# A change to a kernel

A Trainium2 kernel in Tile for eight cores. Each change is traced through the code before it is run; then its result is given, and at the end why.

## The inputs

From the reference program:

~~~python
kernel_name = 'mk_sandwich_d1_jaxref_r4_3aec03'
~~~

The reference program's inputs, by name, type and shape, before any split over the cores:

~~~text
L0_attn_x: bfloat16 [8, 512, 512]
L0_attn_W_DKV: bfloat16 [512, 128]
L0_attn_b_DKV: bfloat16 [128]
L0_attn_W_DQ: bfloat16 [512, 128]
L0_attn_b_DQ: bfloat16 [128]
L0_attn_W_UK: bfloat16 [128, 512]
L0_attn_b_UK: bfloat16 [512]
L0_attn_W_UV: bfloat16 [128, 512]
L0_attn_b_UV: bfloat16 [512]
L0_attn_W_UQ: bfloat16 [128, 512]
L0_attn_b_UQ: bfloat16 [512]
L0_attn_W_KR: bfloat16 [512, 32]
L0_attn_b_KR: bfloat16 [32]
L0_attn_W_QR: bfloat16 [512, 32]
L0_attn_b_QR: bfloat16 [32]
L0_attn_W_O: bfloat16 [512, 512]
L0_attn_b_O: bfloat16 [512]
L0_ffn_router_weight: bfloat16 [16, 512]
L0_ffn_e_bias: bfloat16 [16]
L0_ffn_w_up: bfloat16 [16, 512, 256]
L0_ffn_w_down: bfloat16 [16, 256, 512]
L0_ffn_shared_up: bfloat16 [512, 1024]
L0_ffn_shared_down: bfloat16 [1024, 512]
~~~

## The kernel

This version passes the check below.

~~~python
import math
import numpy as np
import concourse.bass as bass
from concourse import mybir
F32 = mybir.dt.float32
BF16 = mybir.dt.bfloat16
I32 = mybir.dt.int32
U32 = mybir.dt.uint32
ACT = mybir.ActivationFunctionType
ALU = mybir.AluOpType
AX = mybir.AxisListType
MESH = ("core_a", "core_b", "hbm")
def input_shard_spec():
    return {"L0_attn_x": (MESH, None, None)}
def _rope_table():
    pos = np.arange(512, dtype=np.float32)[:, None]
    div = np.exp(np.arange(0, 32, 2, dtype=np.float32) * np.float32(-math.log(10000.0) / 32))
    pe = np.zeros((512, 32), dtype=np.float32)
    pe[:, 0::2] = np.sin(pos * div)
    pe[:, 1::2] = np.cos(pos * div)
    return pe
def kernel(tc, ins, outs):
    nc = tc.nc
    out = outs[0]
    g = {k[3:]: v for k, v in ins.items()}
    x = g["attn_x"]
    import ml_dtypes
    ident_np = np.eye(128, dtype=np.float32)
    identf_d = nc.inline_tensor(ident_np, name="identf")
    identb_d = nc.inline_tensor(ident_np.astype(ml_dtypes.bfloat16), name="identb")
    pe_np = np.tile(_rope_table().T, (4, 1)).astype(np.float32)
    pe_np[32:96] = 0.0
    pe_d = nc.inline_tensor(pe_np, name="pet")
    i4 = np.arange(4, dtype=np.float32)
    i16 = np.arange(16, dtype=np.float32)
    iot_d = nc.inline_tensor(np.tile(np.concatenate([i4, i16])[None], (128, 1)).astype(np.float32), name="iotas")
    from contextlib import ExitStack
    es = ExitStack()
    with es:
        W = es.enter_context(tc.sbuf_pool(name="W", bufs=1))
        S = es.enter_context(tc.sbuf_pool(name="S", bufs=1))
        R = es.enter_context(tc.sbuf_pool(name="R", bufs=3))
        PS = es.enter_context(tc.psum_pool(name="PS", bufs=2))
        PA = es.enter_context(tc.psum_pool(name="PA", bufs=4))
        ats = ExitStack()
        A = ats.enter_context(tc.sbuf_pool(name="A", bufs=1))
        Q = ats.enter_context(tc.sbuf_pool(name="Q", bufs=3))
        def big(dt=F32):
            return PS.tile([128, 1024], dt, name="big")
        def acc(dt=F32):
            return PA.tile([128, 512], dt, name="acc")
        nc.scalar.preload_act_table_set("natural_log_exp_and_others")
        xt = S.tile([128, 4, 512], BF16, name="xt")
        xv = x[:, :, :].rearrange("b (t p) d -> p (b t) d", p=128)
        identb = W.tile([128, 128], BF16, name="identb_s")
        nc.gpsimd.dma_start(out=identb[:], in_=identb_d[:, :])
        for t in range(4):
            (nc.sync, nc.scalar)[t % 2].dma_start(out=xt[:, t, :], in_=xv[:, t, :])
        def wload(name, kt, n, eng):
            t = W.tile([128, kt, n], BF16, name="w_" + name)
            eng.dma_start(out=t[:], in_=g[name][:, :].rearrange("(k p) n -> p k n", p=128))
            return t
        wkr0 = wload("attn_W_KR", 4, 32, nc.sync)
        wqr0 = wload("attn_W_QR", 4, 32, nc.sync)
        wdkv = wload("attn_W_DKV", 4, 128, nc.scalar)
        wdq = wload("attn_W_DQ", 4, 128, nc.sync)
        NB = 24
        bias_rows = A.tile([NB, 128], BF16, name="bias_rows")
        nc.vector.memset(bias_rows[:], 0.0)
        for r0, nm in ((20, "attn_b_DKV"), (21, "attn_b_DQ")):
            nc.gpsimd.dma_start(out=bias_rows[r0:r0 + 1, :], in_=g[nm][:].unsqueeze(0))
        for r0, nm in ((22, "attn_b_KR"), (23, "attn_b_QR")):
            nc.gpsimd.dma_start(
                out=bias_rows[r0:r0 + 1, :].rearrange("o (j c) -> o j c", c=32),
                in_=g[nm][:].unsqueeze(0).unsqueeze(0).broadcast_to([1, 4, 32]),
            )
        for r0, nm in ((0, "attn_b_UK"), (8, "attn_b_UQ")):
            nc.gpsimd.dma_start(out=bias_rows[r0:r0 + 8, 32:96], in_=g[nm][:].rearrange("(r c) -> r c", c=64))
        nc.gpsimd.dma_start(out=bias_rows[16:20, :], in_=g["attn_b_UV"][:].rearrange("(r c) -> r c", c=128))
        wukp = A.tile([128, 8, 128], BF16, name="wukp")
        wuqp = A.tile([128, 8, 128], BF16, name="wuqp")
        for w_, nm in ((wukp, "attn_W_UK"), (wuqp, "attn_W_UQ")):
            nc.gpsimd.memset(w_[:], 0.0)
            w0 = wload(nm, 1, 512, nc.scalar)
            nc.gpsimd.tensor_copy(w_[:, :, 32:96], w0[:, 0, :].rearrange("p (i c) -> p i c", c=64))
        pet = A.tile([128, 512], F32, name="pet_s")
        nc.sync.dma_start(out=pet[:], in_=pe_d[:, :])
        wuv = wload("attn_W_UV", 1, 512, nc.sync)
        wo = wload("attn_W_O", 4, 512, nc.sync)
        bo = W.tile([1, 512], BF16, name="bo")
        nc.gpsimd.dma_start(out=bo[:], in_=g["attn_b_O"][:].unsqueeze(0))
        rw = W.tile([16, 512], BF16, name="rw")
        nc.gpsimd.dma_start(out=rw[:], in_=g["ffn_router_weight"][:, :])
        eb = W.tile([128, 16], BF16, name="eb")
        nc.gpsimd.dma_start(out=eb[:], in_=g["ffn_e_bias"][:].unsqueeze(0).broadcast_to([128, 16]))
        iot = W.tile([128, 20], F32, name="iot")
        nc.gpsimd.dma_start(out=iot[:], in_=iot_d[:, :])
        identf = W.tile([128, 128], F32, name="identf_s")
        nc.gpsimd.dma_start(out=identf[:], in_=identf_d[:, :])
        wsu = wload("ffn_shared_up", 4, 1024, nc.sync)
        wsd = wload("ffn_shared_down", 8, 512, nc.sync)
        wdn = W.tile([128, 16, 2, 512], BF16, name="wdn")
        for e in range(16):
            nc.sync.dma_start(out=wdn[:, e], in_=g["ffn_w_down"][e, :, :].rearrange("(k p) h -> p k h", p=128))
        ones_row = W.tile([1, 128], BF16, name="ones_row")
        nc.vector.memset(ones_row[:], 1.0)
        onesf = W.tile([128, 128], F32, name="onesf")
        nc.vector.memset(onesf[:], 1.0)
        epsT = W.tile([128, 1], F32, name="epsT")
        nc.vector.memset(epsT[:], 1e-5)
        wkr = A.tile([128, 4, 4, 32], BF16, name="wkr")
        wqr = A.tile([128, 4, 4, 32], BF16, name="wqr")
        nc.vector.tensor_copy(wkr[:], wkr0[:].unsqueeze(2).broadcast_to([128, 4, 4, 32]))
        nc.vector.tensor_copy(wqr[:], wqr0[:].unsqueeze(2).broadcast_to([128, 4, 4, 32]))
        def ln_coef(mv, n, tag):
            rs = R.tile([128, n], F32, name="rs" + tag)
            nc.scalar.activation(rs[:], mv[:, :, 1], ACT.Ln, bias=epsT[:], scale=1.0)
            nc.scalar.activation(rs[:], rs[:], ACT.Exp, scale=-0.5)
            nm = R.tile([128, n], F32, name="nm" + tag)
            nc.vector.scalar_tensor_tensor(nm[:], mv[:, :, 0], -1.0, rs[:], ALU.mult, ALU.mult)
            return rs, nm
        def stats(mv, i, src, tag):
            st = R.tile([128, 6], F32, name="st" + tag)
            nc.vector.bn_stats(st[:], src)
            nc.vector.bn_aggr(mv[:, i, :], st[:])
        xnT = A.tile([128, 4, 512], BF16, name="xnT")
        for t in range(4):
            mv = R.tile([128, 1, 2], F32, name="mva")
            stats(mv, 0, xt[:, t, :], "a")
            rs, nm = ln_coef(mv, 1, "a")
            xn = Q.tile([128, 512], BF16, name="xn")
            nc.vector.tensor_scalar(xn[:], xt[:, t, :], rs[:], nm[:], ALU.mult, ALU.add)
            pt = acc(BF16)
            for k in range(4):
                nc.tensor.transpose(pt[:, 128 * k:128 * k + 128], xn[:, 128 * k:128 * k + 128], identb[:])
            nc.scalar.copy(xnT[:, :, 128 * t:128 * t + 128], pt[:].rearrange("p (k c) -> p k c", k=4))
        pb = acc()
        nc.tensor.matmul(pb[:, 0:NB], lhsT=bias_rows[:], rhs=identb[0:NB, 0:NB], start=True, stop=True)
        bcol = W.tile([128, NB], F32, name="bcol")
        nc.vector.tensor_copy(bcol[:], pb[:, 0:NB])
        kr = A.tile([128, 512], BF16, name="kr")
        qr = A.tile([128, 512], BF16, name="qr")
        kS = A.tile([128, 8, 512], BF16, name="kS")
        qS = A.tile([128, 8, 512], BF16, name="qS")
        for w, dst, bi in ((wkr, kr, 22), (wqr, qr, 23)):
            p = acc()
            for k in range(4):
                nc.tensor.matmul(p[:], lhsT=w[:, k].rearrange("p j c -> p (j c)"), rhs=xnT[:, k, :], start=(k == 0), stop=(k == 3))
            nc.vector.scalar_tensor_tensor(dst[:], p[:], bcol[:, bi:bi + 1], pet[:], ALU.add, ALU.mult)
        ckv = A.tile([128, 512], BF16, name="ckv")
        cq = A.tile([128, 512], BF16, name="cq")
        for w, dst, bi in ((wdkv, ckv, 20), (wdq, cq, 21)):
            p = acc()
            for k in range(4):
                nc.tensor.matmul(p[:], lhsT=w[:, k, :], rhs=xnT[:, k, :], start=(k == 0), stop=(k == 3))
            nc.scalar.activation(dst[:], p[:], ACT.Identity, bias=bcol[:, bi:bi + 1])
        def kq(pi):
            for w, src, dst, b0, rp in ((wukp, ckv, kS, 0, kr), (wuqp, cq, qS, 8, qr)):
                p = acc()
                nc.tensor.matmul(p[:], lhsT=w[:, pi, :], rhs=src[:], start=True, stop=True)
                nc.vector.scalar_tensor_tensor(dst[:, pi, :], p[:], bcol[:, b0 + pi:b0 + pi + 1], rp[:], ALU.add, ALU.add)
        vA = [A.tile([128, 16, 33], BF16, name=f"v{i}") for i in range(4)]
        def vproj(kt):
            p = acc()
            nc.tensor.matmul(p[:], lhsT=ckv[:, 128 * kt:128 * kt + 128], rhs=wuv[:, 0, :], start=True, stop=True)
            nc.vector.tensor_copy(vA[kt][:, :, 0:32], p[:].rearrange("p (h c) -> p h c", c=32))
            nc.vector.memset(vA[kt][:, :, 32:33], 1.0)
        isq = 1.0 / math.sqrt(32.0)
        ctxT = [A.tile([128, 512], BF16, name=f"ctx{i}") for i in range(4)]
        rall = S.tile([128, 64], F32, name="rall")
        def finish_ctx(av, hg, half):
            a3 = av[:, 0:264].rearrange("p (q c) -> p q c", c=33)
            rc = rall[:, 32 * half + 8 * hg:32 * half + 8 * hg + 8]
            nc.vector.reciprocal(rc, a3[:, :, 32])
            cn = Q.tile([128, 2, 128], BF16, name="cn")
            nc.vector.tensor_tensor(
                cn[:].rearrange("p q (h c) -> p (q h) c", c=32), a3[:, :, 0:32],
                rc.unsqueeze(2).broadcast_to([128, 8, 32]), ALU.mult)
            yield
            pt = acc(BF16)
            for q in range(2):
                nc.tensor.transpose(pt[:, 128 * q:128 * q + 128], cn[:, q, :], identb[:])
            nc.vector.tensor_scalar(ctxT[hg][:, 256 * half:256 * half + 256], pt[:, 0:256], bcol[:, 16 + hg:17 + hg], None, ALU.add)
        def scores(i):
            half, pi, kp = i // 16, (i % 16) // 2, i % 2
            sc = big()
            for kk in range(2):
                kt = 2 * kp + kk
                for j in range(2):
                    nc.tensor.matmul(
                        sc[:, 512 * j + 256 * kk:512 * j + 256 * kk + 256],
                        lhsT=kS[64 * j:64 * j + 64, pi, 128 * kt:128 * kt + 128],
                        rhs=qS[64 * j:64 * j + 64, pi, 256 * half:256 * half + 256],
                        start=True, stop=True, tile_position=(64 * j, 0))
            P = Q.tile([128, 1024], BF16, name="P")
            nc.scalar.activation(P[:], sc[:], ACT.Exp, scale=isq)
            return P
        def values(i, P, av):
            pi, kp = (i % 16) // 2, i % 2
            hg, pr_ = pi // 2, pi % 2
            for kk in range(2):
                kt = 2 * kp + kk
                for j in range(2):
                    hl = 2 * pr_ + j
                    for q in range(2):
                        c0 = 33 * (4 * q + hl)
                        b0 = 512 * j + 256 * kk + 128 * q
                        nc.tensor.matmul(
                            av[:, c0:c0 + 33], lhsT=P[:, b0:b0 + 128], rhs=vA[kt][:, 4 * hg + hl, :],
                            start=(pr_ == 0 and kt == 0 and j == 0 and q == 0),
                            stop=(pr_ == 1 and kt == 3 and j == 1 and q == 1))
        def attn_max(hg, half):
            av = acc()
            for hl in range(4):
                pi, j = 2 * hg + hl // 2, hl % 2
                for q in range(2):
                    t = 2 * half + q
                    sc = acc()
                    nc.tensor.matmul(sc[:], lhsT=qS[64 * j:64 * j + 64, pi, 128 * t:128 * t + 128],
                                     rhs=kS[64 * j:64 * j + 64, pi, :], start=True, stop=True, tile_position=(64 * j, 0))
                    nb = Q.tile([128, 1], F32, name="nb")
                    nc.vector.tensor_reduce(nb[:], sc[:], AX.X, ALU.max)
                    nc.vector.tensor_scalar(nb[:], nb[:], -isq, None, ALU.mult)
                    P = Q.tile([128, 512], BF16, name="Pm")
                    nc.scalar.activation(P[:], sc[:], ACT.Exp, scale=isq, bias=nb[:])
                    pt = acc(BF16)
                    for kt in range(4):
                        nc.tensor.transpose(pt[:, 128 * kt:128 * kt + 128], P[:, 128 * kt:128 * kt + 128], identb[:])
                    PT = Q.tile([128, 512], BF16, name="PT")
                    nc.vector.tensor_copy(PT[:], pt[:])
                    c0 = 33 * (4 * q + hl)
                    for kt in range(4):
                        nc.tensor.matmul(av[:, c0:c0 + 33], lhsT=PT[:, 128 * kt:128 * kt + 128], rhs=vA[kt][:, 4 * hg + hl, :],
                                         start=(hl == 0 and q == 0 and kt == 0), stop=(hl == 3 and q == 1 and kt == 3))
            for _ in finish_ctx(av, hg, half):
                pass
        zr = S.tile([128, 4, 512], F32, name="zr")
        nmz = S.tile([128, 4], F32, name="nmz")
        xnTb = S.tile([128, 4, 512], BF16, name="xnTb")
        cw = S.tile([128, 4, 16], F32, name="cw")
        rwT = W.tile([128, 4, 16], F32, name="rwT")
        def router_weights():
            pr = acc()
            for k in range(4):
                nc.tensor.matmul(pr[:, 16 * k:16 * k + 16], lhsT=rw[:, 128 * k:128 * k + 128], rhs=identb[0:16, 0:16], start=True, stop=True)
            nc.vector.tensor_copy(rwT[:].rearrange("p k e -> p (k e)"), pr[:, 0:64])
        def post_attn(half):
            t0 = 2 * half
            mv = R.tile([128, 2, 2], F32, name="mvb")
            ps = []
            for i in range(2):
                t = t0 + i
                p = acc()
                for k in range(4):
                    nc.tensor.matmul(p[:], lhsT=ctxT[k][:, 128 * t:128 * t + 128], rhs=wo[:, k, :], start=(k == 0), stop=False)
                nc.tensor.matmul(p[:], lhsT=ones_row[:], rhs=bo[:], start=False, stop=True)
                stats(mv, i, p[:], "b")
                ps.append(p)
                yield
            rs, nm = ln_coef(mv, 2, "b")
            nc.vector.tensor_copy(nmz[:, t0:t0 + 2], nm[:])
            yield
            mv = R.tile([128, 2, 2], F32, name="mvc")
            for i in range(2):
                t = t0 + i
                nc.vector.scalar_tensor_tensor(zr[:, t, :], ps[i][:], rs[:, i:i + 1], xt[:, t, :], ALU.mult, ALU.add)
                stats(mv, i, zr[:, t, :], "c")
            yield
            rs, nm = ln_coef(mv, 2, "c")
            yield
            xnTfs = []
            for i in range(2):
                t = t0 + i
                xn2 = R.tile([128, 512], F32, name="xn2")
                nc.vector.tensor_scalar(xn2[:], zr[:, t, :], rs[:, i:i + 1], nm[:, i:i + 1], ALU.mult, ALU.add)
                pt = acc()
                for k in range(4):
                    nc.tensor.transpose(pt[:, 128 * k:128 * k + 128], xn2[:, 128 * k:128 * k + 128], identf[:])
                xnTf = R.tile([128, 4, 128], F32, name="xnTf")
                yield
                if half == 0:
                    nc.vector.tensor_copy(xnTf[:].rearrange("p k c -> p (k c)"), pt[:])
                    nc.gpsimd.tensor_copy(xnTb[:, :, 128 * t:128 * t + 128], xnTf[:])
                else:
                    nc.scalar.copy(xnTf[:].rearrange("p k c -> p (k c)"), pt[:])
                    nc.gpsimd.tensor_copy(xnTb[:, :, 128 * t:128 * t + 128], xnTf[:])
                xnTfs.append(xnTf)
                yield
            pl = acc()
            for i, xnTf in enumerate(xnTfs):
                for k in range(4):
                    nc.tensor.matmul(pl[:, 16 * i:16 * i + 16], lhsT=xnTf[:, k, :], rhs=rwT[:, k, :], start=(i == 0 and k == 0), stop=(i == 1 and k == 3))
            en = R.tile([128, 2, 16], F32, name="en")
            sg = R.tile([128, 2, 16], F32, name="sg")
            nc.scalar.activation(en[:].rearrange("p i e -> p (i e)"), pl[:, 0:32], ACT.Exp, scale=-1.0)
            yield
            nc.vector.tensor_scalar(en[:], en[:], 1.0, None, ALU.add)
            nc.vector.reciprocal(sg[:], en[:])
            sb = R.tile([128, 8, 4], F32, name="sb")
            nc.vector.tensor_tensor(sb[:].rearrange("p (i g) e -> p i (g e)", i=2), sg[:], eb[:].unsqueeze(1).broadcast_to([128, 2, 16]), ALU.add)
            s6 = R.tile([128, 8, 6], F32, name="s6")
            nc.vector.tensor_tensor(s6[:, :, 0:3], sb[:, :, 0:3], sb[:, :, 1:4], ALU.add)
            nc.vector.tensor_tensor(s6[:, :, 3:5], sb[:, :, 0:2], sb[:, :, 2:4], ALU.add)
            nc.vector.tensor_tensor(s6[:, :, 5:6], sb[:, :, 0:1], sb[:, :, 3:4], ALU.add)
            gs = R.tile([128, 2, 8], F32, name="gs")
            nc.vector.memset(gs[:, :, 4:8], -1e30)
            nc.vector.tensor_reduce(gs[:, :, 0:4], s6[:].rearrange("p (i g) c -> p i g c", i=2), AX.X, ALU.max)
            gi = R.tile([128, 2, 8], U32, name="gi")
            ei = R.tile([128, 2, 8], U32, name="ei")
            gx = R.tile([128, 2, 8], F32, name="gx")
            gm = R.tile([128, 2, 4], F32, name="gm")
            g2 = R.tile([128, 2, 4], F32, name="g2")
            ms = R.tile([128, 2, 16], F32, name="ms")
            em = R.tile([128, 2, 16], F32, name="em")
            e2 = R.tile([128, 2, 16], F32, name="e2")
            def top2(vals, idx, io, n, hot, hot2):
                for i in range(2):
                    nc.vector.max(gx[:, i, :], vals[:, i, :])
                    nc.vector.max_index(idx[:, i, :], gx[:, i, :], vals[:, i, :])
                idf = R.tile([128, 2, 2], F32, name="idf")
                nc.vector.tensor_copy(idf[:], idx[:, :, 0:2])
                iob = io.unsqueeze(1).broadcast_to([128, 2, n])
                nc.vector.tensor_tensor(hot[:], iob, idf[:, :, 0:1].broadcast_to([128, 2, n]), ALU.is_equal)
                nc.vector.tensor_tensor(hot2[:], iob, idf[:, :, 1:2].broadcast_to([128, 2, n]), ALU.is_equal)
                nc.vector.tensor_tensor(hot[:], hot[:], hot2[:], ALU.add)
            top2(gs, gi, iot[:, 0:4], 4, gm, g2)
            nc.vector.tensor_tensor(ms[:].rearrange("p i (g e) -> p (i g) e", e=4), sb[:],
                                    gm[:].rearrange("p i g -> p (i g)").unsqueeze(2).broadcast_to([128, 8, 4]), ALU.mult)
            top2(ms, ei, iot[:, 4:20], 16, em, e2)
            wg = R.tile([128, 2, 16], F32, name="wg")
            nc.vector.tensor_tensor(wg[:], em[:], sg[:], ALU.mult)
            ws = R.tile([128, 2], F32, name="ws")
            nc.vector.tensor_reduce(ws[:], wg[:], AX.X, ALU.add)
            nc.vector.tensor_scalar(ws[:], ws[:], 1e-20, None, ALU.add)
            nc.vector.reciprocal(ws[:], ws[:])
            nc.vector.tensor_tensor(cw[:, t0:t0 + 2, :], wg[:], ws[:].unsqueeze(2).broadcast_to([128, 2, 16]), ALU.mult)
        kq(0)
        kq(1)
        vproj(0)
        fillers = []
        Ps = {0: scores(0), 1: scores(1)}
        for i in range(32):
            half, pi, kp = i // 16, (i % 16) // 2, i % 2
            if pi % 2 == 0 and kp == 0:
                av = acc()
            if i == 0:
                for kt in range(1, 4):
                    vproj(kt)
                router_weights()
            values(i, Ps.pop(i), av)
            if i + 2 < 32:
                Ps[i + 2] = scores(i + 2)
            if half == 0 and kp == 0 and pi + 2 < 8:
                kq(pi + 2)
            for f in list(fillers):
                if next(f, 0) is None:
                    break
                fillers.remove(f)
            if pi % 2 == 1 and kp == 1:
                f = finish_ctx(av, pi // 2, half)
                next(f)
                fillers.insert(0, f)
                if pi == 7:
                    fillers.append(post_attn(half))
        for f in fillers:
            for _ in f:
                pass
        okr = R.tile([128, 64], F32, name="okr")
        okc = R.tile([128, 1], F32, name="okc")
        nc.vector.tensor_scalar(okr[:], rall[:], 1e-30, None, ALU.is_ge)
        nc.vector.scalar_tensor_tensor(okr[:], rall[:], 1e20, okr[:], ALU.is_le, ALU.mult, accum_out=okc[:])
        pf = acc()
        nc.tensor.matmul(pf[0:1, 0:1], lhsT=okc[:], rhs=onesf[:, 0:1], start=True, stop=True)
        flag = S.tile([1, 1], I32, name="flag")
        nc.vector.tensor_scalar(flag[:], pf[0:1, 0:1], 8191.5, None, ALU.is_lt)
        rv = nc.values_load(flag[:], min_val=0, max_val=1)
        with tc.If(rv != 0, preferred_fallthrough_block=False):
            for half in range(2):
                for hg in range(4):
                    attn_max(hg, half)
                for _ in post_attn(half):
                    pass
        ats.close()
        WU = es.enter_context(tc.sbuf_pool(name="WU", bufs=4))
        cwT = S.tile([16, 512], F32, name="cwT")
        for t in range(4):
            pc = acc()
            nc.tensor.transpose(pc[0:16, 0:128], cw[:, t, :], identf[:])
            nc.vector.tensor_copy(cwT[:, 128 * t:128 * t + 128], pc[0:16, 0:128])
        ash = S.tile([128, 8, 512], BF16, name="ash")
        for m in range(4):
            p = big()
            for mm in range(2):
                for k in range(4):
                    c0 = 128 * (2 * m + mm)
                    nc.tensor.matmul(p[:, 512 * mm:512 * mm + 512], lhsT=wsu[:, k, c0:c0 + 128], rhs=xnTb[:, k, :], start=(k == 0), stop=(k == 3))
            r = R.tile([128, 1024], BF16, name="r")
            nc.scalar.activation(r[:], p[:], ACT.Relu)
            nc.vector.tensor_tensor(ash[:, 2 * m:2 * m + 2, :].rearrange("p m n -> p (m n)"), r[:], r[:], ALU.mult)
        M = es.enter_context(tc.sbuf_pool(name="M", bufs=1))
        aex = M.tile([128, 16, 2, 512], BF16, name="aex")
        for e in range(16):
            wup = WU.tile([128, 4, 256], BF16, name="wup")
            nc.sync.dma_start(out=wup[:], in_=g["ffn_w_up"][e, :, :].rearrange("(k p) i -> p k i", p=128))
            pcb = acc()
            nc.tensor.matmul(pcb[:], lhsT=identf[0:16, e:e + 1].broadcast_to([16, 128]), rhs=cwT[:], start=True, stop=True)
            cb = R.tile([128, 512], BF16, name="cb")
            nc.any.tensor_copy(cb[:], pcb[:])
            p = big()
            for mm in range(2):
                for k in range(4):
                    nc.tensor.matmul(p[:, 512 * mm:512 * mm + 512], lhsT=wup[:, k, 128 * mm:128 * mm + 128], rhs=xnTb[:, k, :], start=(k == 0), stop=(k == 3))
            r = R.tile([128, 1024], BF16, name="r")
            nc.scalar.activation(r[:], p[:], ACT.Relu)
            rcb = R.tile([128, 2, 512], BF16, name="rcb")
            nc.vector.tensor_tensor(rcb[:], r[:].rearrange("p (m n) -> p m n", m=2), cb[:].unsqueeze(1).broadcast_to([128, 2, 512]), ALU.mult)
            nc.vector.tensor_tensor(aex[:, e], rcb[:], r[:].rearrange("p (m n) -> p m n", m=2), ALU.mult)
        EV = es.enter_context(tc.sbuf_pool(name="EV", bufs=1))
        ov = out[:, :, :].rearrange("r (t p) d -> t p r d", p=128)
        for t in range(4):
            ts = slice(128 * t, 128 * t + 128)
            p = acc()
            for m in range(8):
                nc.tensor.matmul(p[:], lhsT=ash[:, m, ts], rhs=wsd[:, m, :], start=(m == 0), stop=False)
            for e in range(16):
                for mm in range(2):
                    nc.tensor.matmul(p[:], lhsT=aex[:, e, mm, ts], rhs=wdn[:, e, mm, :], start=False, stop=(e == 15 and mm == 1))
            mv = R.tile([128, 1, 2], F32, name="mvd")
            stats(mv, 0, p[:], "d")
            rs, nm = ln_coef(mv, 1, "d")
            nc.vector.tensor_tensor(nm[:], nm[:], nmz[:, t:t + 1], ALU.add)
            tmp = R.tile([128, 512], F32, name="tmp")
            nc.scalar.activation(tmp[:], p[:], ACT.Identity, bias=nm[:], scale=rs[:])
            yo = S.tile([128, 512], BF16, name=f"yo{t}")
            nc.vector.tensor_tensor(yo[:], tmp[:], zr[:, t, :], ALU.add)
            every = EV.tile([128, 8, 512], BF16, name="every")
            with tc.collective(replica_groups=[list(range(8))], shared_outs=[every[:]], sems=1) as cc:
                (recv,) = cc.sems
                inc = cc.remote_dma_broadcast_einops(every[:], yo[:], remote_sem=recv, repeat="R p f -> S p R f")
                cc.wait_inc(recv, inc, acquire=[every[:]])
            nc.sync.dma_start(out=ov[t], in_=every[:])
~~~

## The check

Each version is built for the chip and then run in the instruction-level simulator with its race detector on. The run must end, and the outputs must be finite and agree with the reference within bounds. A version can fail by a data race, a semaphore race, a deadlock, NaN or inf, wrong values, a read of memory that it has not written, or a refusal by the build. The simulator fills memory that was never written with NaN and refuses most reads of bytes that still belong to an earlier tile. Tile gives a tile its slot at its first write; tiles of one tag take their slots in the order in which the code first writes them, while other ready work may be reordered; a deadlock over slots is found when the kernel is built.

## Change 1, to the kernel above

~~~diff
--- before.py
+++ after.py
@@ -4,6 +4,7 @@
 from concourse import mybir
 F32 = mybir.dt.float32
 BF16 = mybir.dt.bfloat16
+F16 = mybir.dt.float16
 I32 = mybir.dt.int32
 U32 = mybir.dt.uint32
 ACT = mybir.ActivationFunctionType
@@ -31,15 +32,18 @@
     pe_np = np.tile(_rope_table().T, (4, 1)).astype(np.float32)
     pe_np[32:96] = 0.0
     pe_d = nc.inline_tensor(pe_np, name="pet")
-    i4 = np.arange(4, dtype=np.float32)
     i16 = np.arange(16, dtype=np.float32)
-    iot_d = nc.inline_tensor(np.tile(np.concatenate([i4, i16])[None], (128, 1)).astype(np.float32), name="iotas")
+    consts = np.concatenate([i16[:4], i16, 32 * i16 + 1, 480 - 32 * i16, np.ones(16)])
+    iot_d = nc.inline_tensor(np.tile(consts[None], (128, 1)).astype(np.float32), name="iotas")
+    slot_d = nc.inline_tensor(np.tile(np.arange(1, 1025)[None], (128, 1)).astype(np.float16), name="slots")
+    tri_d = nc.inline_tensor(np.triu(np.ones((128, 128)), 1).astype(ml_dtypes.bfloat16), name="tri")
     from contextlib import ExitStack
     es = ExitStack()
     with es:
         W = es.enter_context(tc.sbuf_pool(name="W", bufs=1))
         S = es.enter_context(tc.sbuf_pool(name="S", bufs=1))
-        R = es.enter_context(tc.sbuf_pool(name="R", bufs=3))
+        R = es.enter_context(tc.sbuf_pool(name="R", bufs=2))
+        R1 = es.enter_context(tc.sbuf_pool(name="R1", bufs=1))
         PS = es.enter_context(tc.psum_pool(name="PS", bufs=2))
         PA = es.enter_context(tc.psum_pool(name="PA", bufs=4))
         ats = ExitStack()
@@ -56,14 +60,14 @@
         nc.gpsimd.dma_start(out=identb[:], in_=identb_d[:, :])
         for t in range(4):
             (nc.sync, nc.scalar)[t % 2].dma_start(out=xt[:, t, :], in_=xv[:, t, :])
-        def wload(name, kt, n, eng):
-            t = W.tile([128, kt, n], BF16, name="w_" + name)
+        def wload(name, kt, n, eng, pool=None):
+            t = (pool or W).tile([128, kt, n], BF16, name="w_" + name)
             eng.dma_start(out=t[:], in_=g[name][:, :].rearrange("(k p) n -> p k n", p=128))
             return t
-        wkr0 = wload("attn_W_KR", 4, 32, nc.sync)
-        wqr0 = wload("attn_W_QR", 4, 32, nc.sync)
-        wdkv = wload("attn_W_DKV", 4, 128, nc.scalar)
-        wdq = wload("attn_W_DQ", 4, 128, nc.sync)
+        wkr0 = wload("attn_W_KR", 4, 32, nc.sync, A)
+        wqr0 = wload("attn_W_QR", 4, 32, nc.sync, A)
+        wdkv = wload("attn_W_DKV", 4, 128, nc.scalar, A)
+        wdq = wload("attn_W_DQ", 4, 128, nc.sync, A)
         NB = 24
         bias_rows = A.tile([NB, 128], BF16, name="bias_rows")
         nc.vector.memset(bias_rows[:], 0.0)
@@ -81,29 +85,36 @@
         wuqp = A.tile([128, 8, 128], BF16, name="wuqp")
         for w_, nm in ((wukp, "attn_W_UK"), (wuqp, "attn_W_UQ")):
             nc.gpsimd.memset(w_[:], 0.0)
-            w0 = wload(nm, 1, 512, nc.scalar)
+            w0 = wload(nm, 1, 512, nc.scalar, A)
             nc.gpsimd.tensor_copy(w_[:, :, 32:96], w0[:, 0, :].rearrange("p (i c) -> p i c", c=64))
         pet = A.tile([128, 512], F32, name="pet_s")
         nc.sync.dma_start(out=pet[:], in_=pe_d[:, :])
-        wuv = wload("attn_W_UV", 1, 512, nc.sync)
+        wuv = wload("attn_W_UV", 1, 512, nc.sync, A)
         wo = wload("attn_W_O", 4, 512, nc.sync)
         bo = W.tile([1, 512], BF16, name="bo")
         nc.gpsimd.dma_start(out=bo[:], in_=g["attn_b_O"][:].unsqueeze(0))
-        rw = W.tile([16, 512], BF16, name="rw")
+        rw = A.tile([16, 512], BF16, name="rw")
         nc.gpsimd.dma_start(out=rw[:], in_=g["ffn_router_weight"][:, :])
         eb = W.tile([128, 16], BF16, name="eb")
         nc.gpsimd.dma_start(out=eb[:], in_=g["ffn_e_bias"][:].unsqueeze(0).broadcast_to([128, 16]))
-        iot = W.tile([128, 20], F32, name="iot")
+        iot = W.tile([128, 68], F32, name="iot")
         nc.gpsimd.dma_start(out=iot[:], in_=iot_d[:, :])
+        slots = W.tile([128, 1024], F16, name="slots")
+        nc.gpsimd.dma_start(out=slots[:], in_=slot_d[:, :])
+        tri = W.tile([128, 128], BF16, name="tri_s")
+        nc.gpsimd.dma_start(out=tri[:], in_=tri_d[:, :])
         identf = W.tile([128, 128], F32, name="identf_s")
         nc.gpsimd.dma_start(out=identf[:], in_=identf_d[:, :])
         wsu = wload("ffn_shared_up", 4, 1024, nc.sync)
         wsd = wload("ffn_shared_down", 8, 512, nc.sync)
-        wdn = W.tile([128, 16, 2, 512], BF16, name="wdn")
+        wall = W.tile([128, 16, 2048], BF16, name="wall")
         for e in range(16):
-            nc.sync.dma_start(out=wdn[:, e], in_=g["ffn_w_down"][e, :, :].rearrange("(k p) h -> p k h", p=128))
+            nc.sync.dma_start(out=wall[:, e, 0:1024].rearrange("p (k i) -> p k i", k=4), in_=g["ffn_w_up"][e, :, :].rearrange("(k p) i -> p k i", p=128))
+            nc.sync.dma_start(out=wall[:, e, 1024:2048].rearrange("p (k h) -> p k h", k=2), in_=g["ffn_w_down"][e, :, :].rearrange("(k p) h -> p k h", p=128))
         ones_row = W.tile([1, 128], BF16, name="ones_row")
         nc.vector.memset(ones_row[:], 1.0)
+        onesb = W.tile([128, 128], BF16, name="onesb")
+        nc.vector.memset(onesb[:], 1.0)
         onesf = W.tile([128, 128], F32, name="onesf")
         nc.vector.memset(onesf[:], 1.0)
         epsT = W.tile([128, 1], F32, name="epsT")
@@ -166,7 +177,7 @@
             nc.vector.tensor_copy(vA[kt][:, :, 0:32], p[:].rearrange("p (h c) -> p h c", c=32))
             nc.vector.memset(vA[kt][:, :, 32:33], 1.0)
         isq = 1.0 / math.sqrt(32.0)
-        ctxT = [A.tile([128, 512], BF16, name=f"ctx{i}") for i in range(4)]
+        ctxT = [S.tile([128, 512], BF16, name=f"ctx{i}") for i in range(4)]
         rall = S.tile([128, 64], F32, name="rall")
         def finish_ctx(av, hg, half):
             a3 = av[:, 0:264].rearrange("p (q c) -> p q c", c=33)
@@ -221,12 +232,12 @@
                     nb = Q.tile([128, 1], F32, name="nb")
                     nc.vector.tensor_reduce(nb[:], sc[:], AX.X, ALU.max)
                     nc.vector.tensor_scalar(nb[:], nb[:], -isq, None, ALU.mult)
-                    P = Q.tile([128, 512], BF16, name="Pm")
-                    nc.scalar.activation(P[:], sc[:], ACT.Exp, scale=isq, bias=nb[:])
+                    P = Q.tile([128, 1024], BF16, name="P")
+                    nc.scalar.activation(P[:, 0:512], sc[:], ACT.Exp, scale=isq, bias=nb[:])
                     pt = acc(BF16)
                     for kt in range(4):
                         nc.tensor.transpose(pt[:, 128 * kt:128 * kt + 128], P[:, 128 * kt:128 * kt + 128], identb[:])
-                    PT = Q.tile([128, 512], BF16, name="PT")
+                    PT = Q.tile([128, 512], BF16, name="xn")
                     nc.vector.tensor_copy(PT[:], pt[:])
                     c0 = 33 * (4 * q + hl)
                     for kt in range(4):
@@ -237,7 +248,11 @@
         zr = S.tile([128, 4, 512], F32, name="zr")
         nmz = S.tile([128, 4], F32, name="nmz")
         xnTb = S.tile([128, 4, 512], BF16, name="xnTb")
-        cw = S.tile([128, 4, 16], F32, name="cw")
+        xn2b = S.tile([128, 4, 512], BF16, name="xn2b")
+        D = [S.tile([128, 2, 1024], BF16, name=f"D{i}") for i in range(2)]
+        s8 = [S.tile([128, 2, 8], F32, name=f"s8{i}") for i in range(2)]
+        w12 = [S.tile([128, 2, 2], F32, name=f"w12{i}") for i in range(2)]
+        ecs = [S.tile([1, 16], I32, name=f"ecs{i}") for i in range(2)]
         rwT = W.tile([128, 4, 16], F32, name="rwT")
         def router_weights():
             pr = acc()
@@ -273,6 +288,7 @@
                 t = t0 + i
                 xn2 = R.tile([128, 512], F32, name="xn2")
                 nc.vector.tensor_scalar(xn2[:], zr[:, t, :], rs[:, i:i + 1], nm[:, i:i + 1], ALU.mult, ALU.add)
+                nc.gpsimd.tensor_copy(xn2b[:, t, :], xn2[:])
                 pt = acc()
                 for k in range(4):
                     nc.tensor.transpose(pt[:, 128 * k:128 * k + 128], xn2[:, 128 * k:128 * k + 128], identf[:])
@@ -333,7 +349,57 @@
             nc.vector.tensor_reduce(ws[:], wg[:], AX.X, ALU.add)
             nc.vector.tensor_scalar(ws[:], ws[:], 1e-20, None, ALU.add)
             nc.vector.reciprocal(ws[:], ws[:])
-            nc.vector.tensor_tensor(cw[:, t0:t0 + 2, :], wg[:], ws[:].unsqueeze(2).broadcast_to([128, 2, 16]), ALU.mult)
+            cwr = R.tile([128, 2, 16], F32, name="cwr")
+            nc.vector.tensor_tensor(cwr[:], wg[:], ws[:].unsqueeze(2).broadcast_to([128, 2, 16]), ALU.mult)
+            nc.vector.tensor_scalar(cwr[:], cwr[:], 1e-18, None, ALU.max)
+            nc.scalar.activation(cwr[:], cwr[:], ACT.Ln)
+            nc.scalar.activation(cwr[:], cwr[:], ACT.Exp, scale=0.5)
+            yield
+            emb = R.tile([128, 2, 16], BF16, name="emb")
+            nc.vector.tensor_copy(emb[:], em[:])
+            pd = acc()
+            nc.tensor.matmul(pd[:, 32:48], lhsT=onesb[:], rhs=emb[:, 0, :], start=True, stop=False)
+            nc.tensor.matmul(pd[:, 32:48], lhsT=onesb[:], rhs=emb[:, 1, :], start=False, stop=False)
+            nc.tensor.matmul(pd[:, 0:16], lhsT=tri[:], rhs=emb[:, 0, :], start=False, stop=False)
+            nc.tensor.matmul(pd[:, 16:32], lhsT=tri[:], rhs=emb[:, 1, :], start=False, stop=False)
+            nc.tensor.matmul(pd[:, 16:32], lhsT=onesb[:], rhs=emb[:, 0, :], start=False, stop=True)
+            pos = R.tile([128, 2, 16], F32, name="pos")
+            nc.vector.tensor_copy(pos[:].rearrange("p i e -> p (i e)"), pd[:, 0:32])
+            nn = R.tile([128, 16], F32, name="nn")
+            nc.vector.tensor_scalar(nn[:], pd[:, 32:48], 1.0 / 32, -0.515625, ALU.mult, ALU.add)
+            nc.vector.tensor_scalar(nn[:], nn[:], 12582912.0, None, ALU.add)
+            nc.vector.tensor_scalar(nn[:], nn[:], 12582912.0, 0.0, ALU.subtract, ALU.max)
+            oc = R.tile([128, 16], F32, name="oc")
+            nc.vector.tensor_tensor_scan(oc[:], iot[:, 52:68], nn[:], 0.0, ALU.mult, ALU.add)
+            yield
+            dl = R.tile([128, 16], F32, name="dl")
+            nc.vector.tensor_tensor(dl[:], oc[:], nn[:], ALU.subtract)
+            nc.vector.scalar_tensor_tensor(dl[:], dl[:], 32.0, iot[:, 36:52], ALU.mult, ALU.add)
+            gp = R.tile([128, 2, 16], F32, name="gp")
+            nc.vector.scalar_tensor_tensor(gp[:], pos[:], 31.5, dl[:].unsqueeze(1).broadcast_to([128, 2, 16]), ALU.is_ge, ALU.mult)
+            sm = R.tile([128, 2, 16], F32, name="sm")
+            nc.vector.tensor_tensor(sm[:], pos[:], iot[:, 20:36].unsqueeze(1).broadcast_to([128, 2, 16]), ALU.add)
+            nc.vector.tensor_tensor(sm[:], sm[:], gp[:], ALU.add)
+            nc.vector.tensor_tensor(sm[:], sm[:], em[:], ALU.mult)
+            s8h, w12h = s8[half], w12[half]
+            for i in range(2):
+                nc.vector.max(s8h[:, i, :], sm[:, i, :])
+            le = R1.tile([1, 16, 16], F32, name="le")
+            nc.vector.tensor_tensor(le[:], oc[0:1, :].unsqueeze(1).broadcast_to([1, 16, 16]),
+                                    iot[0:1, 4:20].unsqueeze(2).broadcast_to([1, 16, 16]), ALU.is_le)
+            ef = R.tile([1, 16], F32, name="ef")
+            nc.vector.tensor_reduce(ef[:], le[:], AX.X, ALU.add)
+            nc.vector.tensor_scalar(ecs[half][:], ef[:], 15.0, None, ALU.min)
+            yield
+            wq = R.tile([128, 16], F32, name="wq")
+            for i in range(2):
+                for j in range(2):
+                    nc.vector.scalar_tensor_tensor(wq[:], sm[:, i, :], s8h[:, i, j:j + 1], cwr[:, i, :], ALU.is_equal, ALU.mult, accum_out=w12h[:, i, j:j + 1])
+            for i in range(2):
+                D2 = R1.tile([128, 1024], BF16, name="D2")
+                nc.vector.tensor_scalar(D[half][:, i, :], slots[:], s8h[:, i, 0:1], w12h[:, i, 0:1], ALU.is_equal, ALU.mult)
+                nc.vector.tensor_scalar(D2[:], slots[:], s8h[:, i, 1:2], w12h[:, i, 1:2], ALU.is_equal, ALU.mult)
+                nc.vector.tensor_tensor(D[half][:, i, :], D[half][:, i, :], D2[:], ALU.add)
         kq(0)
         kq(1)
         vproj(0)
@@ -360,8 +426,8 @@
                 f = finish_ctx(av, pi // 2, half)
                 next(f)
                 fillers.insert(0, f)
-                if pi == 7:
-                    fillers.append(post_attn(half))
+                if pi == 7 and half == 0:
+                    fillers.append(post_attn(0))
         for f in fillers:
             for _ in f:
                 pass
@@ -378,64 +444,136 @@
             for half in range(2):
                 for hg in range(4):
                     attn_max(hg, half)
-                for _ in post_attn(half):
-                    pass
+            for _ in post_attn(0):
+                pass
         ats.close()
-        WU = es.enter_context(tc.sbuf_pool(name="WU", bufs=4))
-        cwT = S.tile([16, 512], F32, name="cwT")
-        for t in range(4):
-            pc = acc()
-            nc.tensor.transpose(pc[0:16, 0:128], cw[:, t, :], identf[:])
-            nc.vector.tensor_copy(cwT[:, 128 * t:128 * t + 128], pc[0:16, 0:128])
-        ash = S.tile([128, 8, 512], BF16, name="ash")
-        for m in range(4):
-            p = big()
-            for mm in range(2):
+        M = es.enter_context(tc.sbuf_pool(name="M", bufs=1))
+        M2 = es.enter_context(tc.sbuf_pool(name="M2", bufs=2))
+        NR = 8
+        RG = es.enter_context(tc.sbuf_pool(name="RG", bufs=NR))
+        ring = {}
+        queue = []
+        def pump():
+            while queue and len(ring) < NR:
+                half, c = queue.pop(0)
+                ev = nc.sync.value_load(ecs[half][0:1, c:c + 1], min_val=0, max_val=15)
+                r = RG.tile([128, 2048], BF16, name="ring")
+                nc.sync.dma_start(out=r[:], in_=wall[:, bass.ds(ev, 1), :].rearrange("p o f -> p (o f)"))
+                ring[half, c] = r
+        def wchunk(half, ch):
+            return wall[:, ch, :] if ch < 16 else ring[half, ch - 16][:]
+        def shared_up(half, ash):
+            for m in range(4):
+                p = acc()
+                for mm in range(2):
+                    for k in range(4):
+                        c0 = 128 * (2 * m + mm)
+                        nc.tensor.matmul(p[:, 256 * mm:256 * mm + 256], lhsT=wsu[:, k, c0:c0 + 128],
+                                         rhs=xnTb[:, k, 256 * half:256 * half + 256], start=(k == 0), stop=(k == 3))
+                r = M2.tile([128, 512], BF16, name="r")
+                nc.scalar.activation(r[:], p[:], ACT.Relu)
+                nc.vector.tensor_tensor(ash[:, 2 * m:2 * m + 2, :].rearrange("p m n -> p (m n)"), r[:], r[:], ALU.mult)
+                yield
+        def shared_down(ash, accum):
+            for i in range(2):
+                for m in range(8):
+                    nc.tensor.matmul(accum[:, 512 * i:512 * i + 512], lhsT=ash[:, m, 128 * i:128 * i + 128], rhs=wsd[:, m, :], start=(m == 0), stop=False)
+                yield
+        def moe(half, accum):
+            DwT = M.tile([128, 8, 256], BF16, name="DwT")
+            for sh in range(2):
+                xg = M2.tile([128, 4, 512], BF16, name="xg")
                 for k in range(4):
-                    c0 = 128 * (2 * m + mm)
-                    nc.tensor.matmul(p[:, 512 * mm:512 * mm + 512], lhsT=wsu[:, k, c0:c0 + 128], rhs=xnTb[:, k, :], start=(k == 0), stop=(k == 3))
-            r = R.tile([128, 1024], BF16, name="r")
-            nc.scalar.activation(r[:], p[:], ACT.Relu)
-            nc.vector.tensor_tensor(ash[:, 2 * m:2 * m + 2, :].rearrange("p m n -> p (m n)"), r[:], r[:], ALU.mult)
-        M = es.enter_context(tc.sbuf_pool(name="M", bufs=1))
-        aex = M.tile([128, 16, 2, 512], BF16, name="aex")
-        for e in range(16):
-            wup = WU.tile([128, 4, 256], BF16, name="wup")
-            nc.sync.dma_start(out=wup[:], in_=g["ffn_w_up"][e, :, :].rearrange("(k p) i -> p k i", p=128))
-            pcb = acc()
-            nc.tensor.matmul(pcb[:], lhsT=identf[0:16, e:e + 1].broadcast_to([16, 128]), rhs=cwT[:], start=True, stop=True)
-            cb = R.tile([128, 512], BF16, name="cb")
-            nc.any.tensor_copy(cb[:], pcb[:])
-            p = big()
-            for mm in range(2):
-                for k in range(4):
-                    nc.tensor.matmul(p[:, 512 * mm:512 * mm + 512], lhsT=wup[:, k, 128 * mm:128 * mm + 128], rhs=xnTb[:, k, :], start=(k == 0), stop=(k == 3))
-            r = R.tile([128, 1024], BF16, name="r")
-            nc.scalar.activation(r[:], p[:], ACT.Relu)
-            rcb = R.tile([128, 2, 512], BF16, name="rcb")
-            nc.vector.tensor_tensor(rcb[:], r[:].rearrange("p (m n) -> p m n", m=2), cb[:].unsqueeze(1).broadcast_to([128, 2, 512]), ALU.mult)
-            nc.vector.tensor_tensor(aex[:, e], rcb[:], r[:].rearrange("p (m n) -> p m n", m=2), ALU.mult)
-        EV = es.enter_context(tc.sbuf_pool(name="EV", bufs=1))
+                    p = acc()
+                    for i in range(2):
+                        nc.tensor.matmul(p[:], lhsT=xn2b[:, 2 * half + i, 128 * k:128 * k + 128], rhs=D[half][:, i, 512 * sh:512 * sh + 512], start=(i == 0), stop=(i == 1))
+                    if k % 2:
+                        nc.scalar.copy(xg[:, k, :], p[:])
+                    else:
+                        nc.vector.tensor_copy(xg[:, k, :], p[:])
+                yield
+                for s2 in range(2):
+                    sp = 2 * sh + s2
+                    pt = acc(BF16)
+                    for st in range(2):
+                        for i in range(2):
+                            s0 = 256 * sp + 128 * st
+                            nc.tensor.transpose(pt[:, 256 * st + 128 * i:256 * st + 128 * i + 128], D[half][:, i, s0:s0 + 128], identb[:])
+                    nc.vector.tensor_scalar(DwT[:, 2 * sp:2 * sp + 2, :].rearrange("p s n -> p (s n)"), pt[:], 0.0, None, ALU.is_gt)
+                    ncol = 8 if sp < 3 else 7
+                    pu = acc()
+                    for cc in range(ncol):
+                        w = wchunk(half, 8 * sp + cc)
+                        for m in range(2):
+                            for k in range(4):
+                                nc.tensor.matmul(pu[:, 256 * m + 32 * cc:256 * m + 32 * cc + 32],
+                                                 lhsT=w[:, 256 * k + 128 * m:256 * k + 128 * m + 128],
+                                                 rhs=xg[:, k, 256 * s2 + 32 * cc:256 * s2 + 32 * cc + 32],
+                                                 start=(k == 0), stop=(k == 3))
+                    r = M2.tile([128, 2, 256], BF16, name="ru")
+                    a = M2.tile([128, 2, 256], BF16, name="au")
+                    nw = 32 * ncol
+                    nc.scalar.activation(r[:, :, 0:nw], pu[:].rearrange("p (m n) -> p m n", m=2)[:, :, 0:nw], ACT.Relu)
+                    nc.vector.tensor_tensor(a[:, :, 0:nw], r[:, :, 0:nw], r[:, :, 0:nw], ALU.mult)
+                    yield
+                    for st in range(2):
+                        n4 = min(4, ncol - 4 * st)
+                        py = acc()
+                        for kk in range(2):
+                            for c4 in range(n4):
+                                w = wchunk(half, 8 * sp + 4 * st + c4)
+                                nc.tensor.matmul(py[32 * c4:32 * c4 + 32, :], lhsT=a[:, kk, 128 * st + 32 * c4:128 * st + 32 * c4 + 32],
+                                                 rhs=w[:, 1024 + 512 * kk:1536 + 512 * kk], start=(kk == 0), stop=(kk == 1), tile_position=(0, 32 * c4))
+                        for c4 in range(n4):
+                            ring.pop((half, 8 * sp + 4 * st + c4 - 16), None)
+                        pump()
+                        y = M2.tile([128, 512], BF16, name="y")
+                        if st:
+                            nc.scalar.copy(y[0:32 * n4, :], py[0:32 * n4, :])
+                        else:
+                            nc.vector.tensor_copy(y[0:32 * n4, :], py[0:32 * n4, :])
+                        yield
+                        last = sp == 3 and st == 1
+                        for i in range(2):
+                            nc.tensor.matmul(accum[:, 512 * i:512 * i + 512], lhsT=DwT[0:32 * n4, 2 * sp + st, 128 * i:128 * i + 128], rhs=y[0:32 * n4, :], start=False, stop=last)
         ov = out[:, :, :].rearrange("r (t p) d -> t p r d", p=128)
-        for t in range(4):
-            ts = slice(128 * t, 128 * t + 128)
-            p = acc()
-            for m in range(8):
-                nc.tensor.matmul(p[:], lhsT=ash[:, m, ts], rhs=wsd[:, m, :], start=(m == 0), stop=False)
-            for e in range(16):
-                for mm in range(2):
-                    nc.tensor.matmul(p[:], lhsT=aex[:, e, mm, ts], rhs=wdn[:, e, mm, :], start=False, stop=(e == 15 and mm == 1))
-            mv = R.tile([128, 1, 2], F32, name="mvd")
-            stats(mv, 0, p[:], "d")
-            rs, nm = ln_coef(mv, 1, "d")
-            nc.vector.tensor_tensor(nm[:], nm[:], nmz[:, t:t + 1], ALU.add)
-            tmp = R.tile([128, 512], F32, name="tmp")
-            nc.scalar.activation(tmp[:], p[:], ACT.Identity, bias=nm[:], scale=rs[:])
-            yo = S.tile([128, 512], BF16, name=f"yo{t}")
-            nc.vector.tensor_tensor(yo[:], tmp[:], zr[:, t, :], ALU.add)
-            every = EV.tile([128, 8, 512], BF16, name="every")
-            with tc.collective(replica_groups=[list(range(8))], shared_outs=[every[:]], sems=1) as cc:
-                (recv,) = cc.sems
-                inc = cc.remote_dma_broadcast_einops(every[:], yo[:], remote_sem=recv, repeat="R p f -> S p R f")
-                cc.wait_inc(recv, inc, acquire=[every[:]])
-            nc.sync.dma_start(out=ov[t], in_=every[:])
+        def final(half, accum):
+            t0 = 2 * half
+            for i in range(2):
+                t = t0 + i
+                mv = R.tile([128, 1, 2], F32, name="mvd")
+                p = accum[:, 512 * i:512 * i + 512]
+                stats(mv, 0, p, "d")
+                rs, nm = ln_coef(mv, 1, "d")
+                nc.vector.tensor_tensor(nm[:], nm[:], nmz[:, t:t + 1], ALU.add)
+                tmp = R.tile([128, 512], F32, name="xn2")
+                nc.scalar.activation(tmp[:], p, ACT.Identity, bias=nm[:], scale=rs[:])
+                yo = M2.tile([128, 512], BF16, name="yo")
+                nc.vector.tensor_tensor(yo[:], tmp[:], zr[:, t, :], ALU.add)
+                every = M.tile([128, 8, 512], BF16, name="every")
+                with tc.collective(replica_groups=[list(range(8))], shared_outs=[every[:]], sems=1) as cc:
+                    (recv,) = cc.sems
+                    inc = cc.remote_dma_broadcast_einops(every[:], yo[:], remote_sem=recv, repeat="R p f -> S p R f")
+                    cc.wait_inc(recv, inc, acquire=[every[:]])
+                nc.sync.dma_start(out=ov[t], in_=every[:])
+        def drain(*gens):
+            gens = list(gens)
+            while gens:
+                for f in list(gens):
+                    if next(f, 0) is not None:
+                        gens.remove(f)
+        def chain(*gens):
+            for f in gens:
+                yield from f
+        queue += [(0, c) for c in range(15)]
+        pump()
+        ash = M.tile([128, 8, 256], BF16, name="ash")
+        accA = big()
+        drain(post_attn(1), chain(shared_up(0, ash), shared_down(ash, accA), moe(0, accA)))
+        queue += [(1, c) for c in range(15)]
+        pump()
+        final(0, accA)
+        ash = M.tile([128, 8, 256], BF16, name="ash")
+        accB = big()
+        drain(chain(shared_up(1, ash), shared_down(ash, accB), moe(1, accB)))
+        final(1, accB)
~~~

### Trace

1. Diff, in order.
 - Constants: `iot` grows to 68 columns; new `slots` (fp16, 1..1024) and `tri`.
 - Pools: `R` drops to 2 bufs, new `R1`; several loads move from `W` to `A`; `wall` replaces `wdn`; new `onesb`.
 - `ctxT` moves to `S`; `attn_max` shares tags `P` and `xn`.
 - New `xn2b`, `D`, `s8`, `w12`, `ecs`; `cw` goes.
 - `post_attn` gains slot assignment, using `pd` in one PSUM bank.
 - `post_attn(1)` moves after the `If`.
 - The dense expert loop becomes `moe`, with `ring`, `wchunk`, `shared_up`, `shared_down`, `final` and `drain`; `every` moves to `M`, `yo` to `M2`.

2. Space, late phase, bytes per partition with 32-byte padding.
 - W: `wall` 65536, `wsu` and `wsd` 16384, `wo` 4096, `slots` 2048, `bo` 1024, the small ones 2752; 91840.
 - S: `zr` 8192, `D` 8192, `xt`, `ctxT`, `xnTb`, `xn2b` 16384, small 640; 33408.
 - R: `xn2`, `xnTf` 4096, the small tags about 3168; 7264 × 2 = 14528. R1: 3072.
 - M: 4096 + 4096 + 8192 = 16384. M2: 9216 × 2 = 18432. RG: 4096 × 8 = 32768.
 - Sum 210432, against 208 KiB = 212992, which the Trainium skill (SBUF) gives as roughly usable. It fits by about 2,400. The early phase has A+Q near 55 KiB in place of 66 KiB, so it is smaller.

3. Constant columns: 0:4, 4:20, 20:36 (32e+1), 36:52 (480−32e), 52:68 (ones). Every later slice matches. The loads and the `tri`, `slots` DMAs precede all readers, and dtypes match their sources.

4. Does `pd` accumulate rightly with one start? `pd[:, 32:48]` with `start=True` clears the bank's bits on all four quadrants. The second matmul there adds. `pd[:, 0:16]` and `pd[:, 16:32]` find clear bits and overwrite, and the last adds tile 0's totals to columns 16:32. The Trainium skill's PSUM page describes exactly this first idiom, with disjoint columns. `tri[k,m]=1` for m>k gives an exclusive count.

5. Rounding `nn`. n=32: 1−0.515625=0.484, gives 0. n=33: 0.5156, gives 1. n=64: 1.484, gives 1. n=0: −1, clamped to 0. The magic number is added and stored in fp32 before the subtraction. So nn = max(ceil(n/32)−1, 0). With 512 assignments per half the sum is at most 15, so 31 chunks suffice, matching `ncol = 7` for sp=3.

6. Slots. pos<32: 32e+1+pos. pos≥32: adding `dl` = 32(oc−nn)+480−32e gives pos+481+32(oc−nn), the first slot of chunk 16+(oc−nn) at pos=32. The maximum is 992, and fp16 holds it exactly. `ecs[c]` counts experts with oc≤c, the owner of extra chunk c, clipped to 15. All agrees.

7. Weights. `cwr` holds sqrt(w), placed in `D`; relu² restores w. `DwT` is the 0/1 mask from `is_gt`; sqrt(1e-18)=1e-9 is still positive in bf16. Empty slots give zero columns in `xg`, so finite zeros follow. Rounding sqrt(w) to bf16 costs under one percent.

8. `pu`: groups for m=0 and m=1 share a bank and each starts at k=0, clearing the other's bits. Could group m=1 start before m=0's k=3? The code writes each four-step group complete before the next, and the TensorE page states that matmuls run in program order. The remaining question is whether the scheduler swaps them when `xg[:, 1]` arrives late; the bank-level dependency tracking between TensorE accesses keeps them in queue order. A finished group keeps its data when only bits are cleared. `shared_up` has the same form with `xnTb` complete. It closes, on that tracking.

9. `py`: kk outer, c4 inner, four open groups, but each in its own quadrant `32*c4`; the zero region is per bank × quadrant, so no start touches another. Output partition matches `tile_position`. For sp=3, st=1: n4=3, 96 partitions written, `y[0:96]` and `DwT[0:96]` read. `pu` is read to nw=224, `a` read to 128+96=224. No unwritten byte is read.

10. Ring. The first pump loads (0,0..7). sp=0,1 pop nothing and read `wall`. sp=2 st=0 reads 0..3, pops, then pump loads 8..11; st=1 loads 12..14. sp=3 reads 8..14. The new tile's first write comes after the matmuls that free the old slot, which do not depend on that load. For half 1 eight slots are free again. `ecs[1]` is written by `post_attn(1)`, finished in the first `drain`; `ecs[0]` is rewritten in the `If` before the first pump. The source steps only along the free dimension, at a run-time expert.

11. PSUM slots. `big`: `accA`, `accB` take one each after `scores` is over. `acc`: order p0, up, p1, up, up. p0 and p1 stay until `zr`, leaving two slots for `shared_up` tiles, each read in its own step. `pt` in `post_attn` is held over one yield; `pu`, `py`, `pl`, `pd` are read before theirs. No circular wait appears.

12. R with 2 bufs: `xnTf` has two live at once in the order of the code and has two slots; `xn2` and `stb` likewise; `mvb` one. Old owners are released without needing the later tile.

13. `accA`: `shared_down` starts each of the two banks at m=0, `moe` adds with `start=False`, `stop` at sp=3, st=1. Other groups are in other banks.

14. Lifetimes after `ats.close()`: `post_attn(1)` reads `ctxT` (S), `wo`, `bo`, `rwT`, `eb`, `xt`, all outside A. `rw` is only used in `router_weights`, earlier. In the `If`, all `attn_max` calls precede `post_attn(0)`.

15. `yo` now has two slots, so t=2 rewrites the slot sent at t=0. The broadcast reads `yo[:]` as an operand, so the slot's release depends on that access; `every` had one buffer before too, and keeps its `acquire`.

16. Weighing: no certain fault was found. The tightest points are the roughly 2,400 spare bytes and the shared bank of `pu`. The riskiest new access is the ring reload during `moe`, closed by the read matmuls emitted before `pump()`. The forecast is a pass.

Verdict before the run: it passes the check (chance of passing: 77 in 100).

### Result

The version passed the check.

## Why change 1 passed

A near version deadlocked:

~~~text
concourse.bass_interp.DeadlockException: Deadlock detected!
Tile ring_2620 (needed by I-2621, InstDMACopy from kernel.py::458) is waiting for a slot of tag 'ring' (without tag= or offset=, a tile's tag is its name) of pool 'RG' (bufs=6); all of that tag's slots are held by ring_2554, ring_2565, ring_2576, ring_2587, ring_2598, ring_2609.
If the tiles on a line above must be live at the same time, raise bufs= for their tag or give some of them another tag.
Core 0, ins I-2632, InstDMACopy from kernel.py::458 deadlocked waiting for instruction I-2621, InstDMACopy from kernel.py::458 to start in instruction I-2632
[cut]
~~~

From that version to this one:

~~~diff
--- before.py
+++ after.py
@@ -450,8 +450,11 @@
         M = es.enter_context(tc.sbuf_pool(name="M", bufs=1))
         M2 = es.enter_context(tc.sbuf_pool(name="M2", bufs=2))
-        RG = es.enter_context(tc.sbuf_pool(name="RG", bufs=6))
+        NR = 8
+        RG = es.enter_context(tc.sbuf_pool(name="RG", bufs=NR))
         ring = {}
-        def fetch(half):
-            for c in range(15):
+        queue = []
+        def pump():
+            while queue and len(ring) < NR:
+                half, c = queue.pop(0)
                 ev = nc.sync.value_load(ecs[half][0:1, c:c + 1], min_val=0, max_val=15)
                 r = RG.tile([128, 2048], BF16, name="ring")
@@ -522,4 +525,7 @@
                                 nc.tensor.matmul(py[32 * c4:32 * c4 + 32, :], lhsT=a[:, kk, 128 * st + 32 * c4:128 * st + 32 * c4 + 32],
                                                  rhs=w[:, 1024 + 512 * kk:1536 + 512 * kk], start=(kk == 0), stop=(kk == 1), tile_position=(0, 32 * c4))
+                        for c4 in range(n4):
+                            ring.pop((half, 8 * sp + 4 * st + c4 - 16), None)
+                        pump()
                         y = M2.tile([128, 512], BF16, name="y")
                         if st:
@@ -545,5 +551,5 @@
                 yo = M2.tile([128, 512], BF16, name="yo")
                 nc.vector.tensor_tensor(yo[:], tmp[:], zr[:, t, :], ALU.add)
-                every = M2.tile([128, 8, 512], BF16, name="every")
+                every = M.tile([128, 8, 512], BF16, name="every")
                 with tc.collective(replica_groups=[list(range(8))], shared_outs=[every[:]], sems=1) as cc:
                     (recv,) = cc.sems
@@ -560,9 +566,11 @@
             for f in gens:
                 yield from f
-        fetch(0)
+        queue += [(0, c) for c in range(15)]
+        pump()
         ash = M.tile([128, 8, 256], BF16, name="ash")
         accA = big()
         drain(post_attn(1), chain(shared_up(0, ash), shared_down(ash, accA), moe(0, accA)))
-        fetch(1)
+        queue += [(1, c) for c in range(15)]
+        pump()
         final(0, accA)
         ash = M.tile([128, 8, 256], BF16, name="ash")
~~~

The weakest place is the ring of expert weights in `moe`. At sp=2 the `pu` loop runs `ncol = 8` chunks and reads `wchunk(half, 16)` to `wchunk(half, 23)`, so ring entries c=0 to 7. None of those slots can be released yet: `py` reads the same entries again, and its operand `a` needs the whole of `pu`. Eight ring tiles must therefore be live together. This count comes from the code. `NR = 8` with `bufs=NR` meets it exactly. At sp=3 seven entries, c=8 to 14, are needed. `ring.pop` and `pump()` follow each `py` group, so four slots and then three are refilled only after their last readers are written.

The near version had `bufs=6` and `fetch` wrote all 15 loads at once. Its message shows six tiles holding every slot of tag 'ring' and `ring_2620` waiting for one. These are likely c=0 to 5 and c=6 of half 0. The release of c=0 needs `py`, `py` needs `pu`, and `pu` needs c=6: a cycle. I-2632, likely the next ring load, waits for I-2621 to start.

Moving `every` from the two-slot pool `M2` to the one-slot `M` frees 8192 bytes, which the two extra ring slots use. Whether eight slots with the old `fetch` would also pass is not run.

On a chip. No chip run of this version is shown, and a pass in the simulator leaves that open.

The trace in hindsight. Step 10 decided it: readers stand before `pump()` and do not depend on the load that takes their slot. It gives only the `py` reads, "sp=2 st=0 reads 0..3", and omits that the `pu` loop of sp=2 has already read c=0 to 7. So the exact fit of eight live tiles to `NR = 8` was never counted, and step 16 leaves it out of "the tightest points".

Step 12 is false in "`xn2` and `stb` likewise": each has its last reader written before the next tile of its tag, so one live tile is enough; only `xnTf` has two live in the order of the code.

The byte sums of step 2 recount correctly to 210432. Steps 8 and 15 rested on unprinted builder behaviour: matmul order in `pu`, and release of `yo`. The pass shows no simulator fault from either.

To carry over. When a change streams weights through a ring of slots, count the tiles that one group of matmuls reads before any of them has its last reader, second reads included, and compare that count with `bufs`.
